# A change to a kernel

A Trainium2 kernel in raw Bass for eight cores. Each change is traced through the code before it is run; then its result is given, and at the end why.

## The inputs

From the reference program:

~~~python
kernel_name = 'mk_vit_tower_cls_d1_tok_img4096_r4_7762e8'
~~~

The reference program's inputs, by name, type and shape, before any split over the cores:

~~~text
x: float32 [32, 128, 64, 2]
cls_tok: float32 [1, 1, 1024]
L0_tok_log_dt: float32 [128, 2]
L0_tok_Lambda: float32 [64, 2]
L0_attn_wq: float32 [1024, 1024]
L0_attn_wk: float32 [256, 1024]
L0_attn_wv: float32 [256, 1024]
L0_attn_wo: float32 [1024, 1024]
L0_ffn_bases: int8 [4, 1024, 1024]
L0_ffn_alphas: float32 [4, 1024, 1]
~~~

## The kernel

This version passes the check below. Parts that the changes do not touch are left out, as marked.

~~~python
import math
from contextlib import ExitStack
import numpy as np
import concourse.bass as bass
from concourse import mybir
F32 = mybir.dt.float32
F32R = mybir.dt.float32r
BF16 = mybir.dt.bfloat16
ALU = mybir.AluOpType
ACT = mybir.ActivationFunctionType
AX = mybir.AxisListType
P = 128
NCORES = 8
BATCH = 32
NB = BATCH // NCORES
T = 128
H = T
D = 1024
NS = 64
IC = D // P
# ... lines 21 to 24 left out
NA, NC, ND = 16, 8, 8
# ... lines 26 to 29 left out
MAGIC = 1.5 * 2.0**23
TURN = 6.283185
# ... lines 32 to 36 left out
PW = 256
# ... lines 38 to 40 left out
HC = 8
STEPS = H // HC
XK = 3
QUARTER = STEPS // 4
CW = 32
def host_constants(core):
# ... lines 47 to 49 left out
    e = np.concatenate([np.arange(ND), ND * np.arange(NC), NBT * ((np.arange(NA) + a_first) % NA)])
# ... lines 51 to 53 left out
    upper = [-TURN, half_pi, -TURN, 0, -1, 1, half_pi, 1, -1, root, EPS_LN]
    lower = [TURN, 0, -TURN, half_pi, 1, -1, half_pi, -1, 1, root, EPS_LN]
    signs = np.array([upper if x else lower for x in top], np.float32)
    c["small"] = np.concatenate([exps, signs], axis=1)
# ... lines 58 to 68 left out
def need(engine, semaphore, value):
    if value > 0:
        engine.wait_ge(semaphore, value)
def quarter_columns(t, blocks, quarter):
    return t[:, blocks, :].rearrange("p i (b q h) -> p i b q h", b=NB, q=4)[:, :, :, quarter, :]
def load_rows(sp, mem, io, steps, dst, loaded):
    for k in range(XK):
        sp.wait_ge(mem["tok_stored"][k], 16 * len(range(k, steps.stop, XK)))
# ... lines 77 to 100 stand in the diff
        dt = sb("dt", [P, 2, H])
        small = sb("small", [P, NSMALL])
        lam, exps, signs = small[:, 0:2], small[:, 2:2 + NE], small[:, 2 + NE:NSMALL]
        eshift = sb("eshift", [P, NE])
        g = sb("g", [P, 5])
        lam2 = sb("lam2", [P, 2])
        a = sb("a", [P, 2, H])
        turns = sb("turns", [P, H])
        z = sb("z", [P, 2, 2, H])
        SZ = {"D": H * ND, "C": H * NC, "A": H * NA}
        OFF = {"D": 0, "C": H * ND, "A": H * (ND + NC)}
        phase = sb("phase", [P, sum(SZ.values())])
# ... lines 113 to 117 left out
        A1 = sb("A1", [P, H * NA])
        early = lambda k, first, n: mem["stage"][k][:, first:first + n]
# ... lines 120 to 127 left out
        w1, w2 = early(1, 12 * H, H * NB), early(0, 0, H * NB)
# ... lines 129 to 135 left out
        whole = work[:].rearrange("p k n -> p (k n)")
        PAIRS = HC // 2
        xk = [(mem["last_tokens"] if i == (STEPS - 1) % XK else sb(f"xk{i}", [P, PAIRS * NBT]))[:, 0:PAIRS * NBT]
              for i in range(XK)]
# ... lines 140 to 155 left out
        bias = sb("p_bias", [P, 1])
        pW = [ctx.enter_context(nc.psum_tensor(f"pW{i}", [P, IC, P], F32)) for i in range(2)]
# ... lines 158 to 160 left out
        pD = ctx.enter_context(nc.psum_tensor("pD", [P, H * ND], F32))
        pU = ctx.enter_context(nc.psum_tensor("pU", [P, 512], F32))
        pG = ctx.enter_context(nc.psum_tensor("pG", [P, 512], F32))
# ... lines 164 to 170 left out
        wf_copied = sem("p_wf_copied")
# ... lines 172 to 179 left out
        turns_ready = sem("p_turns_ready")
        a_phase = sem("p_a_phase")
        a_round = sem("p_a_round")
# ... lines 183 to 185 left out
        a_reduced = sem("p_a_reduced")
        y_sin = sem("p_y_sin")
        half2_ready = sem("p_half2_ready")
        c_sin = sem("p_c_sin")
        d_abs = sem("p_d_abs")
        d_sin = sem("p_d_sin")
        a_abs = sem("p_a_abs")
# ... lines 193 to 199 stand in the diff
        g1_ready = sem("p_g1_ready")
        g2_ready = sem("p_g2_ready")
        g_ready = sem("p_g_ready")
        u_ready = sem("p_u_ready")
        multiplied = sem("p_multiplied")
        evicted = sem("p_evicted")
        tok_stored = mem["tok_stored"]
# ... lines 207 to 211 left out
        var_ready = sem("p_var_ready")
        rstd_ready = sem("p_rstd_ready")
        bias_ready = sem("p_bias_ready")
        rows_ready = sem("p_rows_ready")
# ... lines 216 to 222 stand in the diff
                return mem["ch"][:, i, :], mem["cl"][:, i, :], pX[half][:, 0:4 * CW].rearrange("p (i c) -> p i c", i=4)
            return (quarter_columns(mem["th"], i, t - 1), quarter_columns(mem["tl"], i, t - 1),
                    pX[half].rearrange("p (i h b) -> p i b h", i=4, b=NB))
        tile_rows = lambda t: slice(0, CW) if t == 0 else slice(0, P)
        grid = lambda v, ne: v.rearrange("p (h e) -> p h e", e=ne)
        E0 = {"D": 0, "C": ND, "A": ND + NC}
        NEXP = {"D": ND, "C": NC, "A": NA}
        part = lambda n: phase[:, OFF[n]:OFF[n] + SZ[n]]
        mpart = lambda n: mag[:, OFF[n]:OFF[n] + SZ[n]]
        D2, A2 = part("D"), part("A")
        A_CUTS = 4
        a_cut = lambda t, k: t[:, SZ["A"] // A_CUTS * k:SZ["A"] // A_CUTS * (k + 1)]
        def outer(v, n):
            e0, ne = E0[n], NEXP[n]
            return (v.unsqueeze(2).broadcast_to([P, H, ne]),
                    eshift[:, e0:e0 + ne].unsqueeze(1).broadcast_to([P, H, ne]))
        cut = lambda t, i, n: grid(t[:, i * HC * n:(i + 1) * HC * n], n)
# ... lines 240 to 242 left out
        def g_product(U, A, i):
            return (cut(U, i, NB).unsqueeze(3).broadcast_to([P, HC, NB, NA]),
                    cut(A, i, NA).unsqueeze(2).broadcast_to([P, HC, NB, NA]))
        b_view = lambda t: t.rearrange("p (h c d) -> p h c d", h=HC, c=NC)
        g_view = lambda t: t.rearrange("p (h c a) -> p h c a", h=HC, c=NB)
        @block.sync
        def _(sp):
            sp.dma_start(logdt[:], io["log_dt"].partition_broadcast(P)).then_inc(loaded, 16)
            sp.dma_start(alpha[0][:], io["alphas"]).then_inc(alpha_loaded, 16)
            sp.dma_start(delta[:], io["delta"]).then_inc(alpha_loaded, 16)
            sp.dma_start(w1[:], io["W"]).then_inc(w_loaded, 16)
            for half in range(2):
                there, here = slice(NS * half, NS * half + NS), slice(NS * (1 - half), NS * (1 - half) + NS)
                sp.dma_start(w2[there], io["W"][here]).then_inc(w_loaded, 16)
            def store_weights(p):
                sp.wait_ge(wf_copied, 2 * p + 2)
                sp.dma_start(io["wf"][p], wfs[p % 2][:]).then_inc(wf_stored[p % 2], 16)
            store_weights(0)
            store_weights(1)
# ... lines 262 to 268 stand in the diff
                    sp.wait_ge(wf_stored[q % 2], 32)
                    load_rows(sp, mem, io, steps, rows[q + 1], rows_loaded[q])
                else:
                    sp.wait_ge(turned, 2)
                    load_rows(sp, mem, io, steps if q == 2 else steps[:-1], mem["xn"][q - 2], mem["rows_loaded"][q - 2])
            for i in range(STEPS):
# ... lines 275 to 282 stand in the diff
                    n = PANEL_AFTER.index(i)
                    sp.dma_start(mem["stage"][n][:], io["panels"][n]).then_inc(mem["panel_loaded"][n], 16)
            load_quarter(3)
        @block.gpsimd
        def _(pool):
            G_ = nc.gpsimd
            def load_bases(c):
                need(pool, wf_ready, c - NBASE + 1)
                pool.dma_start(base[c % NBASE][:], io["bases"][:, PER * c:PER * (c + 1)]).then_inc(
                    base_loaded[c % NBASE], 16)
            G_.memset(mem["minus_half"][:], -0.5).then_inc(half_ready, 1)
            for c in range(NBASE):
                load_bases(c)
            pool.wait_ge(half_ready, 1)
            v = alpha_part[:].rearrange("p b r -> p (b r)")
            def make_pick(chunks):
                cols = slice(NPARTS * PER * chunks.start, NPARTS * PER * chunks.stop)
# ... lines 300 to 313 stand in the diff
                pool.wait_ge(c_sin, k + 1)
                G_.tensor_tensor(t[:], t[:], mpart("C"), ALU.mult).then_inc(scaled, 1)
# ... lines 316 to 326 stand in the diff
                    r = tile_rows(t)
                    pool.wait_ge(var_ready, t + 1)
# ... lines 329 to 342 stand in the diff
            act.wait_ge(loaded, 32)
            nc.scalar.activation(dt[:], logdt[:], ACT.Exp).then_inc(dt_ready, 1)
            act.wait_ge(z_ready, 1)
            nc.scalar.activation(tanh, z[:, :, 0, :], ACT.Tanh, scale=0.5).then_inc(tanh_ready, 1)
            act.wait_ge(a_ready, 1)
            def magnitudes(name):
                for e in range(NEXP[name]):
                    last = nc.scalar.activation(grid(mpart(name), NEXP[name])[:, :, e], a[:, 0, :], ACT.Exp,
                                                scale=eshift[:, E0[name] + e:E0[name] + e + 1])
                last.then_inc(mag_ready, 1)
            def copy_weights(n):
                p = n // 2
                act.wait_ge(wf_ready, n + 1)
                if n % 2 == 0:
                    need(act, wf_stored[p % 2], 16 * (p // 2))
                nc.scalar.activation(wfs[p % 2][:, :, P * (n % 2):P * (n % 2) + P], pW[min(n, LATE) % 2 if n < LATE else 1][:],
                                     ACT.Copy).then_inc(wf_copied, 1)
            act.wait_ge(tanh_ready, 1)
            nc.scalar.activation(tanh2, tanh[:, 1], ACT.Square).then_inc(tanh2_ready, 1)
            nc.scalar.activation(root2, tanh[:, 1], ACT.Square, scale=-math.sqrt(EPS_TOK) / 2,
                                 bias=signs[:, 9:10]).then_inc(tanh2_ready, 1)
            magnitudes("D")
            magnitudes("C")
            magnitudes("A")
            act.wait_ge(y_phase, 1)
            nc.scalar.activation(sin_y, phase_y[:], ACT.Sin, scale=TURN).then_inc(y_sin, 1)
            act.wait_ge(y_sin, 1)
# ... lines 370 to 375 stand in the diff
                nc.scalar.activation(t[:], t[:], ACT.Sin, scale=signs[:, 2 * k:2 * k + 1],
                                     bias=signs[:, 2 * k + 1:2 * k + 2]).then_inc(c_sin, 1)
            act.wait_ge(d_abs, 1)
# ... lines 379 to 392 stand in the diff
                act.wait_ge(multiplied, i + 1)
                need(act, tok_stored[i % XK], 16 * (i // XK))
                nc.scalar.activation(xk[i % XK], pK[i % 2], ACT.Copy).then_inc(evicted, 1)
                if i in CHUNK_AFTER:
                    copy_weights(CHUNK_AFTER[i])
                for t in after(i, 0):
# ... lines 399 to 408 left out
                    nc.scalar.activation(shift[r], total[r], ACT.Copy, scale=-1.0 / (32 * D)).then_inc(mean_ready, 1)
                    nc.scalar.activation(mean[r], total[r], ACT.Copy, scale=-1.0 / D).then_inc(mean_ready, 1)
                for t in after(i, SQUARE):
                    r = tile_rows(t)
                    act.wait_ge(mean_ready, 2 * t + 2)
                    nc.scalar.activation(unused[r], (mem["xc"] if t == 0 else rows[t])[r], ACT.Square, scale=1.0 / 32,
                                         bias=shift[r], accum_out=squares[r]).then_inc(squares_ready, 1)
                    act.wait_ge(squares_ready, t + 1)
                    nc.scalar.activation(var[r], squares[r], ACT.Identity, bias=signs[r, 10:11]).then_inc(var_ready, 1)
                for t in after(i, NORM):
                    r = tile_rows(t)
                    act.wait_ge(rstd_ready, t + 1)
                    nc.scalar.activation(bias[r], mean[r], ACT.Copy, scale=rstd[r]).then_inc(bias_ready, 1)
                    act.wait_ge(bias_ready, t + 1)
                    nc.scalar.activation(rows[t][r], (mem["xc"] if t == 0 else rows[t])[r], ACT.Identity, scale=rstd[r],
                                         bias=bias[r]).then_inc(rows_ready, 1)
                for t in after(i, HIGH):
                    for half in range(2):
                        act.wait_ge(turned, 2 * t + half + 1)
                        high, _, source = tile_parts(t, half)
                        nc.scalar.activation(high, source, ACT.Copy).then_inc(high_ready, 1)
                if i in SPLIT_AFTER:
                    k = SPLIT_AFTER.index(i)
# ... lines 432 to 438 stand in the diff
        def _(dve):
            n = [0]
            def link(ins):
                n[0] += 1
                ins.then_inc(chain, 1)
                dve.wait_ge(chain, n[0])
# ... lines 445 to 447 left out
            link(V.tensor_scalar(g[:, 0:1], lam[:, 0:1], 0.0, None, ALU.is_gt))
            for i in range(2):
                V.tensor_scalar(a[:, i, :], dt[:, i, :], lam[:, i:i + 1], None, ALU.mult)
            link(V.tensor_scalar(g[:, 4:5], g[:, 0:1], -2.0, 1.0, ALU.mult, ALU.add))
            link(V.tensor_scalar(z[:, 0], a[:], g[:, 4:5], None, ALU.mult))
# ... lines 453 to 455 left out
            link(V.tensor_scalar(g[:, 3:4], g[:, 0:1], -float(NBT * (NA - 1)), None, ALU.mult))
            for k, name in enumerate("DCA"):
                e = slice(E0[name], E0[name] + NEXP[name])
                last = V.tensor_scalar(eshift[:, e], exps[:, e], g[:, k + 1:k + 2], None, ALU.add)
            last.then_inc(a_ready, 1)
# ... lines 461 to 469 stand in the diff
            for k in range(NPARTS):
                last = V.tensor_copy(alpha_part[:, :, k], alpha[k][:])
                if k + 1 < NPARTS:
# ... lines 473 to 478 stand in the diff
            yv = pU[:].rearrange("p (s r h) -> p s r h", s=2, r=2)
            V.tensor_scalar(yv[:, 0], z[:, :, 1, :], 1.0 / TWO_PI, None, ALU.mult)
            link(V.tensor_scalar(yv[:, 1], z[:, :, 1, :], 0.5 / TWO_PI, None, ALU.mult))
            link(V.tensor_scalar(k_y, pU[:], MAGIC, MAGIC, ALU.add, ALU.subtract))
# ... lines 483 to 501 stand in the diff
            link(V.tensor_tensor(ws, half2, ps, ALU.mult))
            sv = two(sin_y[:, 0:2 * H])
            V.scalar_tensor_tensor(m[:, 1], ps, 0.5, sv, ALU.mult, ALU.mult)
            link(V.tensor_tensor(m[:, 0], tanh, ws, ALU.subtract))
            V.tensor_scalar(xs[:, 0], m[:, 1, 1], lam[:, 1:2], None, ALU.mult)
            link(V.tensor_scalar(xs[:, 1], m[:, 1, 1], lam[:, 0:1], None, ALU.mult))
            vs = ws
            V.scalar_tensor_tensor(vs[:, 0], m[:, 0, 1], lam[:, 0:1], xs[:, 0], ALU.mult, ALU.subtract)
            V.scalar_tensor_tensor(vs[:, 1], m[:, 0, 1], lam[:, 1:2], xs[:, 1], ALU.mult, ALU.add)
            u_den = ps[:, 1]
            link(V.tensor_scalar(u_den, tanh2, -1.0, 1.0, ALU.mult, ALU.add))
            link(V.tensor_tensor(u_den, half2[:, 1], u_den, ALU.mult))
            link(V.tensor_tensor(u_den, u_den, tanh2, ALU.add))
            link(V.scalar_tensor_tensor(den, u_den, lam2[:, 0:1], root2, ALU.mult, ALU.add))
            link(V.tensor_tensor(ps[:, 0], den, qs[:, 0], ALU.mult))
            link(V.reciprocal(inv, ps[:, 0]))
            V.tensor_tensor(qs[:, 1], inv, qs[:, 1], ALU.mult)
            V.tensor_tensor(xs, m[:, :, 0], vs[:, 0:1].broadcast_to([P, 2, H]), ALU.mult)
            link(V.tensor_tensor(cr[:], m[:, :, 0], vs[:, 1:2].broadcast_to([P, 2, H]), ALU.mult))
            V.tensor_tensor(cp[:, 0], xs[:, 0], cr[:, 1], ALU.add)
            link(V.tensor_tensor(cp[:, 1], xs[:, 1], cr[:, 0], ALU.subtract))
            F = ws
            link(V.tensor_tensor(F, cp[:], qs[:, 1:2].broadcast_to([P, 2, H]), ALU.mult))
            per_image = lambda t: t.unsqueeze(2).broadcast_to([P, H, NB])
            wv = lambda t: grid(t, NB)
            dve.wait_ge(w_loaded, 48)
            V.scalar_tensor_tensor(wv(pU[:]), per_image(F[:, 1]), signs[:, 8:9], wv(w1), ALU.mult, ALU.mult)
            link(V.tensor_tensor(wv(ut), wv(w2), per_image(F[:, 0]), ALU.mult))
            link(V.tensor_tensor(U2[:], pU[:], ut, ALU.subtract))
            V.scalar_tensor_tensor(wv(pU[:]), per_image(F[:, 0]), signs[:, 7:8], wv(w1), ALU.mult, ALU.mult)
            link(V.tensor_tensor(wv(ut), wv(w2), per_image(F[:, 1]), ALU.mult))
            V.tensor_tensor(pU[:], pU[:], ut, ALU.subtract).then_inc(u_ready, 1)
            dve.wait_ge(mag_ready, 3)
            dve.wait_ge(d_sin, 1)
            V.tensor_tensor(pD[:], pD[:], mpart("D"), ALU.mult).then_inc(d1_scaled, 1)
# ... lines 537 to 543 stand in the diff
                    high, low, source = tile_parts(t, half)
                    V.tensor_tensor(low, source, high.bitcast(F32), ALU.subtract).then_inc(low_ready, 1)
            for i in range(STEPS):
                if i == LOW_AFTER:
                    low_parts(0)
# ... lines 549 to 565 stand in the diff
            def weights(n):
                pe.wait_ge(pick_ready, 1 if n < 2 else 2)
                pe.wait_ge(base_loaded[n % NBASE], 16 * (n // NBASE + 1))
                need(pe, wf_copied, n - 1 if n < LATE else n)
                for b in range(PER):
                    for i in range(IC):
                        for k in range(NPARTS):
                            last = nc.tensor.matmul(pW[n % 2 if n < LATE else 1][:, i, OB * b:OB * (b + 1)],
                                                    base[n % NBASE][:, b, P * i:P * (i + 1)],
                                                    pick[:, NPARTS * (PER * n + b) + k, :],
                                                    start=(k == 0), stop=(k == NPARTS - 1))
# ... lines 577 to 584 stand in the diff
                pe.wait_ge(b2_ready, i + 1)
                pe.wait_ge(g_ready, i + 1)
                need(pe, evicted, i - 1)
                for q in range(PAIRS):
                    for k, b in enumerate((B1, B2)):
                        for r in range(2):
                            h = 2 * q + r
                            last = nc.tensor.matmul(pK[i % 2][64 * r:64 * r + NB * NA, q * NBT:(q + 1) * NBT],
                                                    G[u][:, h * NB * NA:(h + 1) * NB * NA],
                                                    b[u][:, h * NBT:(h + 1) * NBT], start=(k == 0), stop=(k == 1))
                last.then_inc(multiplied, 1)
                if i in CHUNK_AFTER:
                    weights(CHUNK_AFTER[i])
# ... lines 598 to 603 stand in the diff
                        r = tile_rows(t)
                        wide = r.stop
                        for k in range(4):
# ... lines 607 to 609 left out
                        last.then_inc(turned, 1)
# ... lines 611 to 616 left out
ITEMS = ("x", "cv", "cvt", "ck", "ckt", "v", "k", "q", "a", "o", "oc", "y", "f", "fc")
def schedule():
    x = lambda tile: [("x", tile, 0), ("x", tile, 1)]
    y = lambda tile: [("y", tile, 0), ("y", tile, 1)]
    s = [("ns", 2), ("n", 2), ("ns", 3), ("cv",), ("n", 3)] + x(2) + [("kp", 0)] + x(3) + [("kp", 1)]
# ... lines 622 to 640 left out
    for u in range(UNITS + 1):
        for j in range(4):
            if u >= 1:
                s += [("t", u - 1, j)]
            quarter = 4 * u + j - 1
            if 0 <= quarter < 4 * UNITS:
                s += [("ex", quarter // 4, quarter % 4)]
# ... lines 648 to 667 left out
    bank, before, latest, turn = {}, {}, {}, 0
# ... lines 669 to 677 left out
def place_of(panel):
    return panel % RING if panel < F_PANEL else RING if panel == F_PANEL else (panel - 1) % RING
def panel_of(step):
    kind = step[0]
    first = {"cv": V_PANEL, "v": V_PANEL, "ck": K_PANEL, "k": K_PANEL, "q": Q_PANEL, "o": O_PANEL, "f": F_PANEL, "fc": F_PANEL}
# ... lines 683 to 689 stand in the diff
        if step[0] in ITEMS:
            ITEM[step] = len(ITEM)
    LAST_USE = {}
    for step, number in ITEM.items():
# ... lines 694 to 699 left out
    with ExitStack() as ctx:
        sb = lambda n, s, d=F32: ctx.enter_context(nc.sbuf_tensor(n, s, d))
        sem = lambda n: ctx.enter_context(nc.semaphore(n))
        stage, panel_loaded = mem["stage"], mem["panel_loaded"]
# ... lines 704 to 718 left out
        with ExitStack() as early:
            QT = early.enter_context(nc.sbuf_tensor("QT", [P, IC, ROWS], F32))
# ... lines 721 to 725 left out
        V = sb("V", [P, NB, KVW // HD, VE])
# ... lines 727 to 739 left out
        pI = [ctx.enter_context(nc.psum_tensor(f"pI{i}", [P, ROWS], F32)) for i in range(2)]
        pS = [ctx.enter_context(nc.psum_tensor(f"pS{j}", [P, 4 * T], F32)) for j in range(2)]
        pT = [ctx.enter_context(nc.psum_tensor(f"pT{j}", [P, 4 * T], F32)) for j in range(2)]
        pO = [ctx.enter_context(nc.psum_tensor(f"pO{k}", [P, 4 * T], F32)) for k in range(2)]
        item_banks = pI + pT + pS
        outputs = [t[:, 0:8 * VE].rearrange("p (m i e) -> p m i e", i=2, e=VE) for t in pO]
        const_loaded = mem["const_loaded"]
        x_loaded = sem("x_loaded")
        chain = sem("vector_chain")
        var_ready = sem("var_ready")
# ... lines 750 to 755 left out
        split_high, split_low = mem["split_high"], mem["split_low"]
# ... lines 757 to 765 left out
        zeros_ready = sem("zeros_ready")
        exped = sem("exped")
        ecls_ready = sem("ecls_ready")
        pt_ready = sem("pt_ready")
        pt_copied = sem("pt_copied")
# ... lines 771 to 777 stand in the diff
        def parts_of(step):
            kind = step[0]
            if kind == "a":
                b, kb = UNIT[step[1]]
# ... lines 782 to 798 left out
        @block.sync
        def _(sp):
            load_rows(sp, mem, io, range(STEPS - 1, STEPS), xn[1], mem["rows_loaded"][1])
            for n in range(2, PANELS):
                sp.wait_ge(split_low, n - 1)
                need(sp, sum_ready, min(n - 2, F_PANEL - 1) - O_PANEL + 1)
                src = io["panels"][n] if n < F_PANEL else io["wf"][n - F_PANEL].rearrange("p i n -> p (i n)")
                sp.dma_start(stage[n % 2][:], src).then_inc(panel_loaded[n % 2], 16)
                if n == K_PANEL + 3:
                    for b in range(NB):
                        sp.dma_start(x[:, b, :], io["x_tok"][:, b, :]).then_inc(x_loaded, 16)
            stores = 0
            for step in SEQ:
                if step[0] == "f":
                    sp.wait_ge(item_taken, ITEM[step] + 1)
                    _, p, b = step
                    sp.dma_start(io["out"][b, :, panel_cols(p)], x[:, b, panel_cols(p)]).then_inc(stored, 16)
                    stores += 1
                elif step[0] == "fc":
                    sp.wait_ge(item_taken, ITEM[step] + 1)
                    sp.dma_start(io["out_cls"], xc[0:CW, 0:P]).then_inc(stored, 16)
                    stores += 1
            sp.wait_ge(stored, 16 * stores)
        def norm_rows(kind, tile):
            return slice(0, CW) if (kind, tile) == ("m", CLS) else slice(0, P)
# ... lines 824 to 829 stand in the diff
            for step in SEQ:
                kind = step[0]
                if kind in STATS:
                    i = NORMS[STATS[kind], step[1]]
                    rows = norm_rows(STATS[kind], step[1])
                    pool.wait_ge(var_ready, i + 1)
                    nc.gpsimd.tensor_tensor(rstd[i % 2][rows, :], mv[i % 2][rows, 1:2], minus_half[rows, :],
                                            ALU.pow).then_inc(rstd_ready, 1)
                if kind == "low" and step[1] not in VECTOR_SPLITS:
                    n = step[1]
                    pool.wait_ge(split_high, n + 1)
                    if n - 1 in VECTOR_SPLITS:
                        pool.wait_ge(split_low, n)
                    nc.gpsimd.tensor_tensor(wl[place_of(n)].rearrange("p i n -> p (i n)"), stage[n % 2][:],
                                            wh[place_of(n)].rearrange("p i n -> p (i n)").bitcast(F32),
                                            ALU.subtract).then_inc(split_low, 1)
                elif kind == "sums":
# ... lines 847 to 851 left out
                    of_head = stage[n % 2][:].rearrange("p (k m n) -> p k m n", k=2, m=GROUPS)
                    for m in range(1, GROUPS):
# ... lines 854 to 856 left out
                        nc.gpsimd.tensor_tensor(out, of_head[:, :, 0] if m == 1 else out, of_head[:, :, m],
                                                ALU.add).then_inc(done, 1)
                elif kind in ("k", "q"):
# ... lines 860 to 869 left out
                    nc.gpsimd.tensor_tensor(out, rc[r % 2][:], rs[r % 2][:],
                                            ALU.add if kind == "q" else ALU.subtract).then_inc(roped, 1)
        @block.scalar
        def _(act):
            for step in SEQ:
                kind = step[0]
                if kind == "split":
# ... lines 877 to 883 left out
                    nc.scalar.activation(wh[place_of(n)].rearrange("p i n -> p (i n)"), stage[n % 2][:],
                                         ACT.Copy).then_inc(split_high, 1)
# ... lines 886 to 888 left out
                elif kind == "a":
                    kb = UNIT[step[1]][1]
                    act.wait_ge(item_ready, ITEM[step] + 1)
                    nc.scalar.activation(parts_of(step)[0], source_of(step), ACT.Identity,
                                         bias=vcol[:, kb:kb + 1]).then_inc(high_ready, 1)
                elif kind == "ex":
# ... lines 895 to 897 left out
                    for m in range(4):
                        v = quarter_of(pr[par], j)[:, m, :]
                        last = nc.scalar.activation(v, v, ACT.Exp, scale=-1.0, bias=top[par][:, 4 * m + j:4 * m + j + 1])
# ... lines 901 to 909 left out
        @block.vector
        def _(dve):
            V_ = nc.vector
            n = [0]
            def link(ins):
                n[0] += 1
                ins.then_inc(chain, 1)
                dve.wait_ge(chain, n[0])
            def statistics(step):
# ... lines 919 to 928 left out
                link(last)
                need(dve, xn_ready, i - 1)
                link(V_.bn_aggr(mv[i % 2][rows, :], stats[i % 2][rows]))
                V_.tensor_scalar(mv[i % 2][rows, 1:2], mv[i % 2][rows, 1:2], EPS_LN, None, ALU.add).then_inc(var_ready, 1)
            def norm(step):
# ... lines 934 to 941 left out
                V_.tensor_scalar(xn[i % 2][rows, :], src[rows], mv[i % 2][rows, 0:1], rstd[i % 2][rows, :], ALU.subtract,
                                 ALU.mult).then_inc(xn_ready, 1)
            def rotary(step):
# ... lines 945 to 951 left out
                if step[0] == "k":
                    dve.wait_ge(item_taken, number + 1)
                    V_.tensor_scalar(rc[r % 2][:], rc[r % 2][:], kcls[:, step[1]:step[1] + 1], -1.0,
                                     ALU.subtract, ALU.mult).then_inc(key_ready, 1)
            for step in SEQ:
# ... lines 957 to 960 left out
                    statistics(step)
                elif kind in ("n", "m"):
                    norm(step)
# ... lines 964 to 969 stand in the diff
                                     wh[place_of(panel)].rearrange("p i n -> p (i n)").bitcast(F32),
                                     ALU.subtract).then_inc(split_low, 1)
                elif kind in ("x", "y", "a"):
# ... lines 973 to 975 left out
                    if kind == "a":
                        kb = UNIT[step[1]][1]
                        V_.scalar_tensor_tensor(lo, src, vcol[:, kb:kb + 1], hi.bitcast(F32), ALU.add,
                                                ALU.subtract).then_inc(item_taken, 1)
                    else:
                        V_.tensor_tensor(lo, src, hi.bitcast(F32), ALU.subtract).then_inc(item_taken, 1)
                elif kind == "sc":
# ... lines 983 to 988 left out
                    V_.tensor_tensor(v, four(pS[j % 2]), mask[:].unsqueeze(1).broadcast_to([P, 4, T]),
                                     ALU.add).then_inc(masked, 1)
# ... lines 991 to 993 left out
                elif kind == "on":
# ... lines 995 to 999 left out
                    link(V_.tensor_tensor(of_bank(sums), outputs[k][:, :, :, HD], of_bank(ecls), ALU.add))
                    link(V_.reciprocal(of_bank(rec), of_bank(sums)))
# ... lines 1002 to 1006 left out
                elif number is not None:
                    dve.wait_ge(item_ready, number + 1)
                    if kind in ("cv", "ck"):
                        dve.wait_ge(mem["tok_stored"][(STEPS - 1) % XK], 16 * len(range((STEPS - 1) % XK, STEPS, XK)))
                        V_.tensor_copy((vrow if kind == "cv" else krow)[:], bank[:, 0:KVW]).then_inc(item_taken, 1)
# ... lines 1012 to 1019 left out
                    elif kind == "v":
                        dve.wait_ge(item_taken, ITEM["cv",] + 1)
                        by_head = lambda t: t.rearrange("p (h d) -> p h d", d=HD)
                        V_.tensor_tensor(V[:, step[1], :, 0:HD], by_head(bank[:, 0:KVW]), by_head(vrow[:]),
                                         ALU.subtract).then_inc(item_taken, 1)
                    elif kind in ("k", "q"):
                        rotary(step)
                    elif kind in ("o", "f"):
# ... lines 1028 to 1031 left out
                        V_.tensor_tensor(res, bank[:, 0:PW], res, ALU.add).then_inc(item_taken, 1)
                    else:
# ... lines 1034 to 1036 left out
                        V_.tensor_tensor(res, bank[0:CW, 0:width], res, ALU.add).then_inc(item_taken, 1)
        @block.tensor
        def _(pe):
            pe.wait_ge(const_loaded, 48)
# ... lines 1041 to 1047 left out
            C = (ch, cl)
            def key_part(block, quarters):
                W = (wh[place_of(K_PANEL)], wl[place_of(K_PANEL)])
                out = item_banks[BANK["k", block]][:].rearrange("p (b q h) -> p b q h", b=NB, q=4)[:, :, quarters, :]
                rows = [t[:].rearrange("p i (b q h) -> p i b q h", b=NB, q=4)[:, :, :, quarters, :] for t in X]
                c = slice(P * block, P * block + P)
                return three(out, lambda k, i: W[k][:, i, c], lambda k, i: rows[k][:, i])
            def item(step):
# ... lines 1056 to 1059 left out
                panel = panel_of(step)
                if panel is not None:
                    pe.wait_ge(split_low, panel + 1)
                    W = (wh[place_of(panel)], wl[place_of(panel)])
# ... lines 1064 to 1071 left out
                                                   xn[NORMS[norm] % 2][0:rows, c:c + P], ident[0:rows, 0:rows])
                elif kind == "a":
                    u = step[1]
                    pe.wait_ge(on_done, 2 * u + 2)
# ... lines 1076 to 1081 stand in the diff
                    row = vrow if kind == "cvt" else krow
                    for kb in range(2):
                        last = nc.tensor.transpose(bank[:, P * kb:P * (kb + 1)], row[:, P * kb:P * (kb + 1)], ident[:])
                elif kind == "v":
# ... lines 1086 to 1108 left out
            for step in SEQ:
                kind = step[0]
                if kind in ITEMS:
# ... lines 1112 to 1117 stand in the diff
                    if j % 2 == 1:
                        continue
                    b, kb = UNIT[u]
                    if j == 0:
# ... lines 1122 to 1149 left out
def build(nc, io):
    with ExitStack() as ctx:
        io["x_tok"] = nc.dram_tensor("x_tok", [H, NB, D], F32, kind="Internal").ap()
        io["wf"] = nc.dram_tensor("wf", [D // PW, P, IC, PW], F32, kind="Internal").ap()
        mem = {"stage": [ctx.enter_context(nc.sbuf_tensor(f"stage{i}", [P, IC * PW], F32)) for i in range(2)],
               "panel_loaded": [ctx.enter_context(nc.semaphore(f"panel_loaded{i}")) for i in range(2)]}
        for name, shape in (("xc", [P, D]), ("ident", [P, P]), ("mask", [P, T]), ("rope", [P, 2 * T]), ("minus_half", [P, 1])):
            mem[name] = ctx.enter_context(nc.sbuf_tensor(name, shape, F32))
        with ExitStack() as early:
            mem["mag"] = early.enter_context(nc.sbuf_tensor("mag", [P, 2 * IC * PW], F32))
            mem["base"] = [early.enter_context(nc.sbuf_tensor(f"base{i}", [P, IC * ROWS], BF16)) for i in range(4)]
        for name, shape in (("w0", [P, 2, IC, PW]), ("th", [P, IC, ROWS]), ("tl", [P, IC, ROWS]), ("w1", [P, 2, IC, PW]),
                            ("ch", [P, IC, CW]), ("cl", [P, IC, CW])):
            mem[name] = ctx.enter_context(nc.sbuf_tensor(name, shape, F32R))
        mem["last_tokens"] = ctx.enter_context(nc.sbuf_tensor("last_tokens", [P, HC * NBT], F32))
        mem["xn"] = [ctx.enter_context(nc.sbuf_tensor(f"xn{i}", [P, D], F32)) for i in range(2)]
        for name in ("const_loaded", "xc_loaded", "split_high", "split_low"):
# ... lines 1167 to 1174 stand in the diff
    from concourse.bass_utils import run_bass_kernel_spmd
    lay = np.ascontiguousarray
    f = lambda a: np.asarray(a)
    heads = lambda w: w.reshape(2, 4, GROUPS, HD, -1).transpose(0, 2, 1, 3, 4).reshape(D, -1)
# ... lines 1179 to 1199 left out
    io = {}
    for name, a in cores[0].items():
        io[name] = nc.dram_tensor("in_" + name, a.shape, mybir.dt.from_np(a.dtype), kind="ExternalInput").ap()
    io["out"] = nc.dram_tensor("out_tokens", (NB, T, D), F32, kind="ExternalOutput").ap()
    io["out_cls"] = nc.dram_tensor("out_cls", (CW, P), F32, kind="ExternalOutput").ap()
    build(nc, io)
# ... lines 1206 to 1211 left out
~~~

## The check

Each version is built for the chip and then run in the instruction-level simulator with its race detector on. The run must end, and the outputs must be finite and agree with the reference within bounds. A version can fail by a data race, a semaphore race, a deadlock, NaN or inf, wrong values, a read of memory that it has not written, or a refusal by the build. The simulator fills memory that was never written with NaN and refuses most reads of bytes that still belong to an earlier tile.

## Change 1, to the kernel above

~~~diff
--- before.py
+++ after.py
@@ -77,24 +77,25 @@
     first, count = steps.start % QUARTER * HC * NB, len(steps) * HC * NB
     src = io["x_tok"][steps.start * HC:steps.stop * HC].rearrange("h b n -> (h b) n")
     sp.dma_start(dst[first:first + count, :], src).then_inc(loaded, 16)
-def prelude(nc, mem, io):
+def prelude(nc, mem, io, block, scope):
     CHUNKS = D // P
     PER = P // OB
     NBASE = 4
     DEEP = 3
-    LATE = 6
-    START = (0, 2 * QUARTER - 1, 3 * QUARTER - 1)
+    LATE = 5
+    START = (2, 2 * QUARTER - 1, 3 * QUARTER - 1)
     SQUARE, NORM, TURN_ROWS, HIGH, RSTD = 1, 2, 4, 5, 5
-    LOW_AFTER = 9
+    LOW_AFTER = 11
     after = lambda i, lag: [t for t, first in enumerate(START) if min(first + lag, STEPS - 1) == i]
     before = lambda i, lag: [t for t, first in enumerate(START) if min(first + lag, STEPS) == i]
-    PANEL_AFTER = (2, 6)
-    SPLIT_AFTER = (6, 10)
-    CHUNK_AFTER = {0: LATE, 2: LATE + 1}
-    STORE_AFTER = 3
+    PANEL_AFTER = (0, 2)
+    SPLIT_AFTER = (9, 11)
+    CHUNK_AFTER = {0: LATE, 1: LATE + 1, 3: LATE + 2}
+    STORE_AFTER = {1: 2, 5: 3}
+    A_QUARTERS = {1: 1, 4: 2, 7: 3}
     with ExitStack() as ctx:
         sb = lambda n, s, d=F32: ctx.enter_context(nc.sbuf_tensor(n, s, d))
-        sem = lambda n: ctx.enter_context(nc.semaphore(n))
+        sem = lambda n: scope.enter_context(nc.semaphore(n))
         NE = ND + NC + NA
         NSMALL = 2 + NE + 11
         logdt = sb("logdt", [P, 2, H])
@@ -193,7 +194,8 @@
         a_sin = sem("p_a_sin")
         d1_scaled = sem("p_d1_scaled")
         scaled = sem("p_scaled")
-        a_scaled = sem("p_a_scaled")
+        a1_scaled = sem("p_a1_scaled")
+        a2_scaled = sem("p_a2_scaled")
         chain = sem("p_vector_chain")
         b1_ready = sem("p_b1_ready")
         b2_ready = sem("p_b2_ready")
@@ -216,7 +218,7 @@
         turned = sem("p_turned")
         high_ready = sem("p_high_ready")
         low_ready = sem("p_low_ready")
-        block = ctx.enter_context(nc.Block())
+        mem["tokens_multiplied"], mem["tokens_evicted"], mem["early_low"], mem["rows_turned"] = multiplied, evicted, low_ready, turned
         def tile_parts(t, half):
             i = slice(4 * half, 4 * half + 4)
             if t == 0:
@@ -262,7 +264,6 @@
             for name in ("ident", "mask", "rope"):
                 sp.dma_start(mem[name][:], io[name]).then_inc(mem["const_loaded"], 16)
             sp.dma_start(mem["xc"][:], io["cls"].partition_broadcast(P)).then_inc(mem["xc_loaded"], 16)
-            store_weights(2)
             def load_quarter(q):
                 steps = range(QUARTER * q, QUARTER * (q + 1))
                 if q < 2:
@@ -275,8 +276,8 @@
                 sp.wait_ge(evicted, i + 1)
                 dst = io["x_tok"][i * HC:(i + 1) * HC].rearrange("(q r) b (a p) -> (r b a) q p", r=2, p=NBT)
                 sp.dma_start(dst, xk[i % XK].rearrange("r (q p) -> r q p", p=NBT)).then_inc(tok_stored[i % XK], 16)
-                if i == STORE_AFTER:
-                    store_weights(3)
+                if i in STORE_AFTER:
+                    store_weights(STORE_AFTER[i])
                 if i % QUARTER == 0 and i > 0:
                     load_quarter(i // QUARTER - 1)
                 if i in PANEL_AFTER:
@@ -300,14 +301,14 @@
                 shape = [P, cols.stop - cols.start, OB]
                 G_.tensor_tensor(pick[:, cols], deltab[:].unsqueeze(1).broadcast_to(shape),
                                  v[:, cols].unsqueeze(2).broadcast_to(shape), ALU.mult).then_inc(pick_ready, 1)
+            pool.wait_ge(turns_ready, 1)
+            G_.tensor_tensor(grid(A2, NA), *outer(turns[:], "A"), ALU.mult).then_inc(a_phase, 1)
+            pool.wait_ge(a_round, 1)
+            G_.tensor_tensor(A2, A2, whole[:, 0:SZ["A"]], ALU.subtract).then_inc(a_reduced, 1)
             pool.wait_ge(parts_ready, 1)
             make_pick(range(0, 2))
             make_pick(range(2, CHUNKS))
-            pool.wait_ge(turns_ready, 1)
-            G_.tensor_tensor(grid(A2, NA), *outer(turns[:], "A"), ALU.mult).then_inc(a_phase, 1)
             load_bases(NBASE)
-            pool.wait_ge(a_round, 1)
-            G_.tensor_tensor(A2, A2, whole[:, 0:SZ["A"]], ALU.subtract).then_inc(a_reduced, 1)
             load_bases(NBASE + 1)
             pool.wait_ge(mag_ready, 1)
             for k, t in enumerate((C1, C2)):
@@ -316,11 +317,12 @@
                 load_bases(NBASE + 2 + k)
             pool.wait_ge(d_sin, 2)
             G_.tensor_tensor(D2, D2, mpart("D"), ALU.mult).then_inc(scaled, 1)
-            for t in range(2):
-                pool.wait_ge(a_sin, t + 1)
-                G_.tensor_tensor((A1[:], A2)[t], (A1[:], A2)[t], mpart("A"), ALU.mult).then_inc(a_scaled, 1)
+            def scale_a2(quarter):
+                v = a_cut(A2, quarter)
+                G_.tensor_tensor(v, v, a_cut(mpart("A"), quarter), ALU.mult).then_inc(a2_scaled, 1)
+            pool.wait_ge(a_sin, 2)
+            scale_a2(0)
             pool.wait_ge(scaled, 3)
-            pool.wait_ge(a_scaled, 2)
             pool.wait_ge(u_ready, 1)
             def norm_parts(i):
                 for t in before(i, RSTD):
@@ -329,14 +331,21 @@
                     G_.tensor_tensor(rstd[r], var[r], mem["minus_half"][r], ALU.pow).then_inc(rstd_ready, 1)
             for i in range(STEPS):
                 norm_parts(i)
+                if i in A_QUARTERS:
+                    scale_a2(A_QUARTERS[i])
                 need(pool, multiplied, i - DEEP + 1)
+                if i % (STEPS // A_CUTS) == 0:
+                    pool.wait_ge(a2_scaled, i // (STEPS // A_CUTS) + 1)
                 G_.tensor_tensor(b_view(B2[i % DEEP]), *b_product(C2, D2, i), ALU.mult).then_inc(b2_ready, 1)
                 G_.tensor_tensor(g_view(G2[i % DEEP]), *g_product(U2, A2, i), ALU.mult).then_inc(g2_ready, 1)
             norm_parts(STEPS)
-            pool.wait_ge(mem["split_high"], 2)
-            G_.tensor_tensor(mem["w1"][:, 1].rearrange("p i n -> p (i n)"), mem["stage"][1][:],
-                             mem["w1"][:, 0].rearrange("p i n -> p (i n)").bitcast(F32),
-                             ALU.subtract).then_inc(mem["split_low"], 1)
+            for k in range(2):
+                pool.wait_ge(mem["split_high"], k + 1)
+                if k == 1:
+                    pool.wait_ge(mem["split_low"], 1)
+                G_.tensor_tensor(mem[f"w{k}"][:, 1].rearrange("p i n -> p (i n)"), mem["stage"][k][:],
+                                 mem[f"w{k}"][:, 0].rearrange("p i n -> p (i n)").bitcast(F32),
+                                 ALU.subtract).then_inc(mem["split_low"], 1)
         @block.scalar
         def _(act):
             act.dma_start(small[:], io["small"]).then_inc(loaded, 16)
@@ -370,6 +379,8 @@
             nc.scalar.activation(half2, two(sin_y[:, 2 * H:4 * H]), ACT.Square).then_inc(half2_ready, 1)
             act.wait_ge(d_phase, 1)
             nc.scalar.activation(D1a[:], D2, ACT.Abs).then_inc(d_abs, 1)
+            act.wait_ge(a_reduced, 1)
+            nc.scalar.activation(A1[:], A2, ACT.Abs).then_inc(a_abs, 1)
             copy_weights(0)
             act.wait_ge(c_phase, 2)
             for k, t in enumerate((C1, C2)):
@@ -379,14 +390,11 @@
             nc.scalar.activation(pD[:], D1a[:], ACT.Sin, scale=-TURN, bias=signs[:, 6:7]).then_inc(d_sin, 1)
             nc.scalar.activation(D2, D2, ACT.Sin, scale=TURN).then_inc(d_sin, 1)
             copy_weights(1)
-            act.wait_ge(a_reduced, 1)
-            nc.scalar.activation(A1[:], A2, ACT.Abs).then_inc(a_abs, 1)
             act.wait_ge(a_abs, 1)
+            nc.scalar.activation(A1[:], A1[:], ACT.Sin, scale=-TURN, bias=signs[:, 6:7]).then_inc(a_sin, 1)
             copy_weights(2)
-            nc.scalar.activation(A1[:], A1[:], ACT.Sin, scale=-TURN, bias=signs[:, 6:7]).then_inc(a_sin, 1)
-            copy_weights(3)
             nc.scalar.activation(A2, A2, ACT.Sin, scale=TURN).then_inc(a_sin, 1)
-            for n in range(4, LATE):
+            for n in range(3, LATE):
                 copy_weights(n)
             n_var = [0]
             for i in range(STEPS):
@@ -432,7 +440,8 @@
                     act.wait_ge(mem["panel_loaded"][k], 16)
                     if k == 0:
                         act.wait_ge(scaled, 3)
-                        act.wait_ge(a_scaled, 2)
+                        act.wait_ge(a1_scaled, A_CUTS)
+                        act.wait_ge(a2_scaled, A_CUTS)
                     nc.scalar.activation(mem[f"w{k}"][:, 0].rearrange("p i n -> p (i n)"), mem["stage"][k][:],
                                          ACT.Copy).then_inc(mem["split_high"], 1)
         @block.vector
@@ -461,9 +470,11 @@
             dve.wait_ge(a_ready, 1)
             V.tensor_scalar(turns[:], a[:, 1, :], 1.0 / TWO_PI, None, ALU.mult).then_inc(turns_ready, 1)
             turns_p = pG[:, 0:H]
+            V.tensor_tensor(lam2[:, 0:1], lam[:, 0:1], lam[:, 0:1], ALU.mult)
+            V.tensor_tensor(lam2[:, 1:2], lam[:, 1:2], lam[:, 1:2], ALU.mult)
             link(V.tensor_scalar(turns_p, a[:, 1, :], 1.0 / TWO_PI, None, ALU.mult))
-            k_d, k_y, k_c = whole[:, 2048:3072], whole[:, 3072:3584], whole[:, 3584:4608]
-            k_a = whole[:, 0:SZ["A"]]
+            V.tensor_tensor(lam2[:, 0:1], lam2[:, 0:1], lam2[:, 1:2], ALU.add)
+            k_d, k_y = whole[:, 2048:3072], whole[:, 3072:3584]
             link(V.tensor_tensor(grid(pD[:], ND), *outer(turns_p, "D"), ALU.mult))
             dve.wait_ge(alpha_loaded, 32)
             V.tensor_copy(deltab[:], delta[:])
@@ -473,6 +484,8 @@
                     link(last)
                     link(V.tensor_tensor(alpha[k + 1][:], alpha[k][:], alpha_part[:, :, k], ALU.subtract))
             last.then_inc(parts_ready, 1)
+            dve.wait_ge(a_phase, 1)
+            V.tensor_scalar(whole[:, 0:SZ["A"]], A2, MAGIC, MAGIC, ALU.add, ALU.subtract).then_inc(a_round, 1)
             link(V.tensor_scalar(k_d, pD[:], MAGIC, MAGIC, ALU.add, ALU.subtract))
             V.tensor_tensor(D2, pD[:], k_d, ALU.subtract).then_inc(d_phase, 1)
             dve.wait_ge(z_ready, 1)
@@ -483,19 +496,17 @@
             V.tensor_tensor(phase_y[:], pU[:], k_y, ALU.subtract).then_inc(y_phase, 1)
             f_c = part("C")
             link(V.tensor_tensor(grid(f_c, NC), *outer(turns_p, "C"), ALU.mult))
-            link(V.tensor_scalar(k_c, f_c, MAGIC, MAGIC, ALU.add, ALU.subtract))
-            link(V.tensor_tensor(f_c, f_c, k_c, ALU.subtract))
+            halves = [f_c[:, 512 * k:512 * k + 512] for k in range(2)]
+            V.tensor_scalar(pU[:], halves[0], MAGIC, MAGIC, ALU.add, ALU.subtract)
+            link(V.tensor_scalar(pG[:], halves[1], MAGIC, MAGIC, ALU.add, ALU.subtract))
+            V.tensor_tensor(halves[0], halves[0], pU[:], ALU.subtract)
+            link(V.tensor_tensor(halves[1], halves[1], pG[:], ALU.subtract))
             for k, t in enumerate((C1, C2)):
                 V.scalar_tensor_tensor(t[:], f_c, signs[:, 4 + k:5 + k], f_c, ALU.mult, ALU.max).then_inc(c_phase, 1)
-            dve.wait_ge(a_phase, 1)
-            V.tensor_scalar(k_a, A2, MAGIC, MAGIC, ALU.add, ALU.subtract).then_inc(a_round, 1)
             ps = two(pU[:, 0:2 * H])
             qs = two(pU[:, 2 * H:4 * H])
             ws, xs = two(pG[:, 0:2 * H]), two(pG[:, 2 * H:4 * H])
             dve.wait_ge(tanh2_ready, 2)
-            V.tensor_tensor(lam2[:, 0:1], lam[:, 0:1], lam[:, 0:1], ALU.mult)
-            link(V.tensor_tensor(lam2[:, 1:2], lam[:, 1:2], lam[:, 1:2], ALU.mult))
-            V.tensor_tensor(lam2[:, 0:1], lam2[:, 0:1], lam2[:, 1:2], ALU.add)
             V.tensor_scalar(ps, tanh, 1.0, None, ALU.add)
             link(V.tensor_scalar(qs, tanh, -1.0, 1.0, ALU.mult, ALU.add))
             dve.wait_ge(half2_ready, 1)
@@ -537,7 +548,11 @@
             dve.wait_ge(u_ready, 1)
             dve.wait_ge(d1_scaled, 1)
             dve.wait_ge(scaled, 3)
-            dve.wait_ge(a_scaled, 1)
+            def scale_a1(quarter):
+                v = a_cut(A1[:], quarter)
+                V.tensor_tensor(v, v, a_cut(mpart("A"), quarter), ALU.mult).then_inc(a1_scaled, 1)
+            dve.wait_ge(a_sin, 1)
+            scale_a1(0)
             def low_parts(t):
                 for half in range(2):
                     dve.wait_ge(high_ready, 2 * t + half + 1)
@@ -549,17 +564,16 @@
                 u = i % DEEP
                 need(dve, multiplied, i - DEEP + 1)
                 need(dve, g_ready, i)
+                if i in A_QUARTERS:
+                    scale_a1(A_QUARTERS[i])
+                if i % (STEPS // A_CUTS) == 0:
+                    dve.wait_ge(a1_scaled, i // (STEPS // A_CUTS) + 1)
                 V.tensor_tensor(g_view(pG[:]), *g_product(pU[:], A1, i), ALU.mult).then_inc(g1_ready, 1)
                 V.tensor_tensor(b_view(B1[u]), *b_product(C1, pD, i), ALU.mult).then_inc(b1_ready, 1)
                 dve.wait_ge(g1_ready, i + 1)
                 dve.wait_ge(g2_ready, i + 1)
                 V.tensor_tensor(G[u], pG[:], G2[u], ALU.add).then_inc(g_ready, 1)
             low_parts(1)
-            dve.wait_ge(var_ready, len(START))
-            dve.wait_ge(mem["split_high"], 1)
-            V.tensor_tensor(mem["w0"][:, 1].rearrange("p i n -> p (i n)"), mem["stage"][0][:],
-                            mem["w0"][:, 0].rearrange("p i n -> p (i n)").bitcast(F32),
-                            ALU.subtract).then_inc(mem["split_low"], 1)
             low_parts(2)
         @block.tensor
         def _(pe):
@@ -577,8 +591,7 @@
                 last.then_inc(wf_ready, 1)
             for n in range(LATE):
                 weights(n)
-            pe.wait_ge(mem["const_loaded"], 48)
-            pe.wait_ge(wf_copied, LATE - 1)
+            pe.wait_ge(wf_copied, LATE)
             for i in range(STEPS):
                 u = i % DEEP
                 pe.wait_ge(b1_ready, i + 1)
@@ -598,6 +611,7 @@
                 for t in after(i, TURN_ROWS):
                     pe.wait_ge(rows_ready, t + 1)
                     if t == 0:
+                        pe.wait_ge(mem["const_loaded"], 48)
                         pe.wait_ge(wf_copied, CHUNKS)
                     for half in range(2):
                         need(pe, low_ready, 2 * (t - 1) + half + 1)
@@ -683,7 +697,7 @@
     if kind not in first:
         return None
     return first[kind] + (step[1] // 2 if kind == "q" else step[1] if kind in ("o", "f") else 0)
-def transformer(nc, mem, io):
+def transformer(nc, mem, io, block):
     SEQ = schedule()
     ITEM = {}
     for step in SEQ:
@@ -771,7 +785,6 @@
         pv_done = sem("pv_done")
         on_done = sem("on_done")
         stored = sem("stored")
-        block = ctx.enter_context(nc.Block())
         tile_cols = lambda b: slice(T * b, T * (b + 1))
         panel_cols = lambda p: slice(PW * p, PW * (p + 1))
         four = lambda bank: bank[:].rearrange("p (i t) -> p i t", i=4)
@@ -824,6 +837,9 @@
         @block.gpsimd
         def _(pool):
             pool.wait_ge(const_loaded, 48)
+            for k in range(XK):
+                pool.wait_ge(mem["tok_stored"][k], 16 * len(range(k, STEPS, XK)))
+            pool.wait_ge(mem["rows_turned"], 6)
             nc.gpsimd.memset(V[:, :, :, HD:VE], 1.0).then_inc(ones_ready, 1)
             for t in pr:
                 nc.gpsimd.memset(t[:].rearrange("p (n k) -> p n k", k=TZ)[:, :, T:TZ], 0.0).then_inc(zeros_ready, 1)
@@ -964,6 +980,8 @@
                 elif kind == "low" and step[1] in VECTOR_SPLITS:
                     panel = step[1]
                     dve.wait_ge(split_high, panel + 1)
+                    if panel == 2:
+                        dve.wait_ge(split_low, 2)
                     if panel - 1 not in VECTOR_SPLITS:
                         dve.wait_ge(split_low, panel)
                     V_.tensor_tensor(wl[place_of(panel)].rearrange("p i n -> p (i n)"), stage[panel % 2][:],
@@ -1076,6 +1094,9 @@
                     for i in range(4):
                         last = nc.tensor.transpose(bank[:, i * T:(i + 1) * T], ob[u % 2][:, i * T:(i + 1) * T], ident[:])
                 elif kind in ("cv", "ck"):
+                    if kind == "cv":
+                        pe.wait_ge(mem["early_low"], 2)
+                        pe.wait_ge(mem["tokens_evicted"], STEPS)
                     last = three(bank[:, 0:KVW], lambda k, i: C[k][:, i, 0:1].broadcast_to([P, P]), lambda k, i: W[k][:, i, :])
                 elif kind in ("cvt", "ckt"):
                     pe.wait_ge(item_taken, ITEM[kind[:2],] + 1)
@@ -1112,6 +1133,7 @@
                     item(step)
                 elif kind == "kp":
                     pe.wait_ge(split_low, K_PANEL + 1)
+                    pe.wait_ge(mem["early_low"], 6)
                     key_part(step[1], KEY_PARTS[0])
                 elif kind == "sc":
                     _, u, j = step
@@ -1167,8 +1189,9 @@
             mem[name] = ctx.enter_context(nc.semaphore(name))
         mem["tok_stored"] = [ctx.enter_context(nc.semaphore(f"tok_stored{i}")) for i in range(XK)]
         mem["rows_loaded"] = [ctx.enter_context(nc.semaphore(f"rows_loaded{i}")) for i in range(2)]
-        prelude(nc, mem, io)
-        transformer(nc, mem, io)
+        block = ctx.enter_context(nc.Block())
+        prelude(nc, mem, io, block, ctx)
+        transformer(nc, mem, io, block)
 def kernel(x, cls_tok, L0_tok_log_dt, L0_tok_Lambda, L0_attn_wq, L0_attn_wk, L0_attn_wv, L0_attn_wo,
            L0_ffn_bases, L0_ffn_alphas):
     import concourse.bacc as bacc
~~~

### Trace

1. Hunks, in order.
 - `prelude` takes `block, scope`; `LATE` 6→5, `START[0]` 0→2, `LOW_AFTER` 11, panels after (0, 2), splits after (9, 11), late chunks {0:5, 1:6, 3:7}, stores {1:2, 5:3}, `A_QUARTERS`. Semaphores outlive the prelude.
 - `a_scaled` becomes `a1_scaled`/`a2_scaled`; the prelude's own Block goes; four semaphores enter `mem`.
 - SP: `store_weights(2)` moves into the loop.
 - Pool: the A phase comes before the picks; A2 is scaled by quarters; both low splits of panels 0 and 1.
 - ACT: A1 `Abs` earlier; copies reordered; split 0 waits on both new counts.
 - DVE: `lam2` and `a_round` earlier; C rounding through `pU`/`pG`; A1 by quarters; panel 0 low split removed.
 - PE: `wf_copied` `LATE`; `const_loaded` moved to the first turn.
 - Transformer: shared block; new waits on Pool, DVE and PE.

2. Can the new early A phase deadlock? Pool waits `turns_ready`, increments `a_phase`, waits `a_round`. DVE computes alpha parts from DMAs, increments `parts_ready`, then waits `a_phase`. Neither wait points back. ACT waits `a_reduced` before `copy_weights(0)`; Pool reaches it without needing ACT beyond `a_ready` inputs. `load_bases(4)` needs `wf_ready` 1, which needs picks, issued just before. `load_bases(6)` needs `wf_ready` 3; `weights(2)` needs `wf_copied` 1, and copy 0 precedes the C sines. `load_bases(7)` needs `wf_ready` 4, so `wf_copied` 2; copy 1 follows the D sines, which wait only on `d_abs`. No cycle exists.

3. Bytes in the moved rounding: `whole[:, 0:2048]` is written before `make_pick` now, where formerly it was after. Among printed names `k_d` is 2048:3072 and `k_y` 3072:3584, disjoint. Where `alpha_part`, `deltab` and `pick` live is left out; nothing printed puts them there.

4. C rounding. `pU` (512 fp32, one bank) still feeds `V.tensor_tensor(phase_y[:], pU[:], k_y...)`; the following linked C outer completes after it on the FIFO engine, so `pU` is free. `pG[:, 0:H]` holds `turns_p`, whose last read is that linked op. Each subtract has one SBUF and one PSUM tensor, within the limit of one PSUM input that the Trainium skill's PSUM page gives. Both results precede the linked second subtract, and the next overwrite of `pU` comes after it. `lam2[:, 0:1]` is added after the link that covers both squares.

5. Weight chunks. `weights(4)` uses `pW[0]`; PE waits `wf_copied` 5 before the loop, so every early chunk is out of `pW`. Chunk 5 at i=0 uses `pW[1]` with `wf_copied` ≥ 5; chunk 6 needs 6, copied by ACT at i=0; chunk 7 needs 7, copied at i=1. Copy 4 needs `wf_stored[0]` 16, from store 0. Copy 6 needs `wf_stored[1]` 16, from store 1. SP store 2 at i=1 needs `wf_copied` 6; store 3 at i=5 needs 8, reached by ACT at i=3. `load_quarter(0)` at i=4 waits `wf_stored[0]` 32 after store 2; `load_quarter(1)` at i=8 waits `wf_stored[1]` 32 after store 3. All satisfiable.

6. A quarters. A quarter is 512 columns, 32 h, four steps of 8. Quarter 0 precedes the loop; i=4 needs count 2, from i=1; i=8 needs 3, from i=4; i=12 needs 4, from i=7. Pool waited `a_sin` 2, DVE `a_sin` 1 and `mag_ready` 3. Pool waited only `mag_ready` 1, but `a_sin` follows all ACT magnitudes, so `mpart("A")` is written. ACT's split at i=9 needs counts of 4, reached at i=7 on both engines.

7. `w0` lies over the freed `mag` (16 KiB each). `w0[:, 0]` covers D and C; `w0[:, 1]` covers A. ACT waits `scaled` 3 and both counts of 4, and DVE's D scaling precedes its A quarters. Pool's low split waits `split_high` 1, so it inherits the order. `th` and `tl` lie over `base`; tile 1 rows reach them after PE waited `wf_copied` 8.

8. Row pipeline. Tile 0: sums at ACT i=2, square 3, norm 4, waiting `rstd_ready` 1. Pool makes it in `norm_parts(7)`, after step 6, which needs `multiplied` 4; ACT at i=4 has already seen 5. Turn at PE i=6, high at ACT i=7, low at DVE i=11; PE at i=11 waits `low_ready` 2 after its own step 11 products, and DVE issued `low_parts(0)` before step 11. Tile 1 norm at 9 needs Pool 12, so `multiplied` 9: met. Tile 2 norm at 13 needs `norm_parts(16)`, so `multiplied` 13: met. PE turn 2 at i=15 needs `low_ready` 4, from DVE after its loop. Each closes.

9. Panel loads moved earlier: stage 0 after `evicted` 1, stage 1 after `evicted` 3. The printed residents `w1`, `w2` are read by DVE before `u_ready`; PE step 0 requires `g_ready`, after that. Residents on the left-out lines cannot be judged.

10. The lost barrier between the blocks.
 - SP: `load_rows` waits all `tok_stored`, so every token store has finished reading `xk`. Stage 0 is refilled after `split_low` 1, which Pool gives after reading it.
 - Pool: memsets of `V` and `pr` wait every `tok_stored` and `rows_turned` 6 = 3 tiles × 2 halves. By then PE has read the last prelude `rows`, and ACT only copies PSUM to `th`.
 - ACT: panel 2 arrives by SP after those stores and after Pool's step 15, so its split is covered.
 - DVE: panel 2 waits `split_low` 2, keeping the count in order after Pool's two.

11. PSUM handover. By allocation order `pI` takes banks 0–1 (`pW0`), `pS` 2–3 (`pW1`), `pT` 4–5 (`pD`), `pO` 6–7 (`pU`, `pG`). `cv` waits `tokens_evicted` 16, which implies all `multiplied`, hence DVE's reads of `pD` and the ACT reads of `pK` are done. `early_low` 2 also makes `ch`, `cl` complete. `pX` is on a left-out line, but the `wf_copied` 8 wait suggests `pW1`. `item_banks = pI + pT + pS` places `pS` last; `kp` waits `early_low` 6, implying both high and low reads of `pX`. If the bank turns began at the first entry of `item_banks`, cv and the two tile-2 items would use banks 0, 1, 4, before the `kp` wait. The `BANK` code itself is not shown.

12. Remaining question: DVE's first transformer writes, `stats` and `mv` for `ns 2`. DVE is past `low_parts(2)`, so `high_ready` 6 is seen and ACT's and PE's prelude work is done. Pool's last rstd is done too, since `rows_ready` 3 depends on it. Stores of steps 13 and 14 from `xk` could be in flight; whether `stats` overlaps those buffers depends on left-out allocations and waits. `ns 3` needs the step 15 rows. No printed line shows an overlap.

13. Names and build: `k_c`, `k_a` have no remaining printed use; prelude semaphores carry `p_` names, apart from transformer names. No space grows.

14. Weighing: no certain fault was found. The riskiest new accesses are transformer writes over freed prelude memory; `pool.wait_ge(mem["rows_turned"], 6)` with the `tok_stored` waits closes the main one. A data race through hidden aliases (`stats`, stage, `whole`) is the residual risk. The forecast is that the version will pass.

Verdict before the run: it passes the check (chance of passing: 70 in 100).

### Result

The version passed the check. It also gave the right result on a Trainium2 chip.

## Why change 1 passed

A near version failed with a data race:

~~~text
RaceCondition: Single-core race (core 0)
WRITE(pr0) without proper synchronization with prior op READ(wfs1) which is PE instruction #1041, but this WRITE is only synchronized with PE instructions through #1040.
Prior Instruction I-1783 :  PE Matmult wait:S[p_low_ready]>=3 out=[dt.float32@pW1_set:[[1024, 128], [1, 128]]] in=[dt.float32@ident_set:[[128, 128], [1, 128]], dt.float32@wfs1_set:[[2048, 128], [1, 128]]] start_tensor_calc=True stop_tensor_calc=True is_transpose=True tile_size=(128, 128) tile_position=(0, 0) 
Current Instruction I-1874 :  PL Memset out=[dt.float32@pr0_set+128:[[2064, 128], [129, 16]]] mode=Const constant=0  update:S[zeros_ready]++1
~~~

From that version to this one:

~~~diff
--- before.py
+++ after.py
@@ -219,5 +219,5 @@
         high_ready = sem("p_high_ready")
         low_ready = sem("p_low_ready")
-        mem["tokens_multiplied"], mem["tokens_evicted"], mem["early_low"] = multiplied, evicted, low_ready
+        mem["tokens_multiplied"], mem["tokens_evicted"], mem["early_low"], mem["rows_turned"] = multiplied, evicted, low_ready, turned
         def tile_parts(t, half):
             i = slice(4 * half, 4 * half + 4)
@@ -840,4 +840,5 @@
             for k in range(XK):
                 pool.wait_ge(mem["tok_stored"][k], 16 * len(range(k, STEPS, XK)))
+            pool.wait_ge(mem["rows_turned"], 6)
             nc.gpsimd.memset(V[:, :, :, HD:VE], 1.0).then_inc(ones_ready, 1)
             for t in pr:
~~~

The weakest place is the merged Block. Before the change, `prelude` and `transformer` each entered their own `nc.Block()`, and that boundary kept transformer writes such as Pool's memset of `pr` behind prelude reads such as PE's. Now each engine runs straight on, so Pool's memset of `pr` needs its own waits.

Of the waits added before those memsets, the near version had only the ones on `tok_stored`. These chain through `evicted` to `multiplied`, so they prove the products done, but not the row transposes that PE issues after them. The message shows exactly that gap: the memset of `pr0` was synchronized with PE through #1040, while PE #1041, which reads `wfs1`, was not covered. That instruction waits `S[p_low_ready]>=3`, which is `2 * (t - 1) + half + 1` at t=2, half=0: the first half of the last tile, turned at step 15.

The differing lines publish `turned` as `mem["rows_turned"]` and add `pool.wait_ge(mem["rows_turned"], 6)`. Each half ends with `last.then_inc(turned, 1)`, so 3 tiles × 2 halves give 6, and the wait passes only after the last transpose.

The rule comes from the message: a write into reused bytes must be ordered after the last read of the old tenant, here on another engine. The allocation that puts `pr0` over `wfs1` is not printed. The run on the chip was right; no run of the near version on a chip is shown.

The trace in hindsight. The forecast was right. Step 10 decided it: it names the Pool memsets, both waits, and the count 3 × 2 = 6. 

Step 11's guess that `pX` is in `pW1` is confirmed by the message, whose transpose writes `pW1`; its "banks 0, 1, 4" is wrong: the unprinted `BANK` code gives banks 1, 4, 5. Steps 3, 9 and 12 rest on left-out allocations (`alpha_part`, `pick`, the stage residents, `stats`). The pass settles that the detector reported no race at any of them, including the stores of steps 13 and 14.

To carry over. When two phases that reuse memory are merged into one block, list the last reader of each reused buffer on every engine and check that the first new writer is ordered after that reader, not only after an earlier instruction of the same engine.
